# A change to a kernel

A Trainium2 kernel in raw Bass. Each change is traced through the code before it is run; then its result is given, and at the end why.

## The inputs

From the reference program:

~~~python
kernel_name = 'mk_dlrm_tower_d1_rec_r8_98f66c'
~~~

The reference program's inputs, by name, type and shape:

~~~text
r_dense_t: float32 [512, 256]
ids: int32 [512, 26]
tbl_0: float32 [1000, 64]
tbl_1: float32 [1250, 64]
tbl_2: float32 [1000, 64]
tbl_3: float32 [1250, 64]
tbl_4: float32 [125000, 64]
tbl_5: float32 [1250, 64]
tbl_6: float32 [1250, 64]
tbl_7: float32 [125000, 64]
tbl_8: float32 [125000, 64]
tbl_9: float32 [1250, 64]
tbl_10: float32 [1000, 64]
tbl_11: float32 [12500, 64]
tbl_12: float32 [1000, 64]
tbl_13: float32 [1250, 64]
tbl_14: float32 [1000, 64]
tbl_15: float32 [1250, 64]
tbl_16: float32 [1250, 64]
tbl_17: float32 [12500, 64]
tbl_18: float32 [1250, 64]
tbl_19: float32 [1250, 64]
tbl_20: float32 [1250, 64]
tbl_21: float32 [1000, 64]
tbl_22: float32 [1250, 64]
tbl_23: float32 [1000, 64]
tbl_24: float32 [1250, 64]
tbl_25: float32 [1000, 64]
W_top1: float32 [768, 512]
b_top1: float32 [512]
W_top2: float32 [512, 256]
b_top2: float32 [256]
W_top3: float32 [256, 1]
L0_rec_Wd: float32 [128, 256]
L0_rec_gd: float32 [128]
L0_rec_bd: float32 [128]
L0_rec_Ws: float32 [128, 64]
L0_rec_gs: float32 [128]
L0_rec_bs: float32 [128]
L0_rec_Wsi: float32 [32, 26]
L0_rec_gsi: float32 [32]
L0_rec_bsi: float32 [32]
L0_rec_Wl: float32 [512, 528]
L0_rec_gl: float32 [512]
L0_rec_bl: float32 [512]
~~~

## The kernel

This version passes the check below. Parts that the changes do not touch are left out, as marked.

~~~python
from contextlib import ExitStack
import numpy as np
import concourse.bass as bass
from concourse import mybir
B = 512
NF = 26
D = 64
E = 128
P = 32
MAXD, USED = 512, 384
DD = 256
H1, H2 = 512, 256
EPS = 1e-5
BT = 128
ROUNDS = B // BT
TILES = BT * NF // 128
STARTS = [0, 4, 8, 10, 14, 18, 20, 24, TILES]
GROUPS = len(STARTS) - 1
GT = 4
BANK_B = 16
BANKS = BT // BANK_B
PATTERN = 13
HALF = 64
BLK = 4
CHUNKS = 5
QUARTERS = 4
ZB = BT // QUARTERS
ZS = BANK_B // QUARTERS
Z_COPIES = ((0, 3), (3, 6), (6, BANKS))
# ... lines 30 to 48 stand in the diff
    n = BANK_B // 2
    mm, base = m % (BANKS // 2), PATTERN * (m // (BANKS // 2))
    parts = []
    for tt in range(n * NF * mm // HALF, (n * NF * (mm + 1) - 1) // HALF + 1):
        first, last = HALF * tt // NF, (HALF * tt + HALF - 1) // NF
        lo, hi = max(first, n * mm), min(last, n * mm + n - 1)
        parts.append((base + tt, tt, P * (lo - n * mm), P * (hi + 1 - n * mm), lo - first, hi + 1 - first))
    return parts
# ... lines 57 to 59 left out
VEC = {}
# ... lines 61 to 65 left out
def dlrm_tower(nc, tbl, ids, base, ident, vecs, bs_row, ws_t, wsi_rows, places, slots, dense_t, wd_t, wl_chunks, picks, w1, w2, out):
# ... lines 67 to 69 left out
    with ctx:
        def sb(name, shape, dt=fp32):
            return ctx.enter_context(nc.sbuf_tensor(name, shape, dt))
        def ps(name, shape):
            return ctx.enter_context(nc.psum_tensor(name, shape, fp32))
        def sem(name):
            return ctx.enter_context(nc.semaphore(name))
        idx = sb("idx", [128, ROUNDS * TILES], i32)
        idx_base = sb("idx_base", [128, ROUNDS * TILES], i32)
        identity = sb("identity", [128, 128])
# ... lines 80 to 83 left out
        ws_c = sb("ws_c", [128, E])
        wsi = sb("wsi", [128, PATTERN, BLK, P])
# ... lines 86 to 89 left out
        dense = sb("dense", [128, DD // 128, B])
        wd = sb("wd", [128, DD // 128, E])
        wl = sb("wl", [128, CHUNKS, MAXD])
# ... lines 93 to 97 left out
        w_top1 = sb("w_top1", [128, TOPK, H1])
        w_top2 = sb("w_top2", [128, H1 // 128, H2])
        eps = sb("eps", [128, 1])
        def col(name, k=0, n=1):
            at = VEC[name][0] + k
            return vec[:, at:at + n]
# ... lines 104 to 108 left out
        x_t = sb("x_t", [128, B])
        emb = sb("emb", [128, TILES, D])
        emb_t = sb("emb_t", [128, 2, GT // 2, 128])
        u_sq = sb("u_sq", [128, 2, GT, E])
        u_var = sb("u_var", [128, 2, GT])
        u_std = sb("u_std", [128, 2, GT])
        u_rstd = sb("u_rstd", [128, 2, GT])
        u_norm = sb("u_norm", [128, TILES, E])
        y = sb("y", [128, 2, BANK_B, P])
        y_sq = sb("y_sq", [128, 2, BANK_B, P])
# ... lines 119 to 130 stand in the diff
        carrier = sb("carrier", [128, 1])
        l_std = sb("l_std", [128, 1])
        l_rstd = sb("l_rstd", [128, 1])
        l_norm = sb("l_norm", [128, USED])
        l_t = sb("l_t", [128, USED // 128, BT])
# ... lines 136 to 143 stand in the diff
        ws_in, wsi_in, dense_in, wd_in = (sem(n) for n in ("ws_in", "wsi_in", "dense_in", "wd_in"))
        wl_in, pick_in, w1_in, w2_in = (sem(n) for n in ("wl_in", "pick_in", "w1_in", "w2_in"))
        slot_in, placed_mm = sem("slot_in"), sem("placed_mm")
        gb_ready, mix_step, sum_mm, wl_sum_ready, wl_scaled = (
            sem(n) for n in ("gb_ready", "mix_step", "sum_mm", "wl_sum_ready", "wl_scaled"))
        idx_ready = sem("idx_ready")
        gathered = [sem(f"gathered{q}") for q in range(GROUPS)]
        filled = sem("filled")
        ws_step, wsi_step = sem("ws_step"), sem("wsi_step")
        shift_mm, shift_ready, sx_mm, sx_ready = (sem(n) for n in ("shift_mm", "shift_ready", "sx_mm", "sx_ready"))
        x_mm, x_stat, x_aggr, x_root, x_inv, x_norm, x_tr, x_ready = (
            sem(n) for n in ("x_mm", "x_stat", "x_aggr", "x_root", "x_inv", "x_norm", "x_tr", "x_ready"))
        emb_turned, emb_copied = sem("emb_turned"), sem("emb_copied")
        u_mm, u_squared, u_root, u_inv, u_scaled = (
# ... lines 158 to 172 stand in the diff
        def live(g):
            return 0 <= g < STEPS
        def round_at(s, lag):
            r = (s - lag) // GROUPS
            return r if (s - lag) % GROUPS == 0 and 0 <= r < LAST else None
        def due(s, lag):
# ... lines 179 to 197 stand in the diff
        def _(sp):
            sp.dma_start(idx[:, :], ids).then_inc(ids_in, 16)
            sp.dma_start(idx_base[:, :], base).then_inc(base_in, 16)
# ... lines 201 to 203 left out
            sp.dma_start(identity[:, :], ident).then_inc(ident_in, 16)
# ... lines 205 to 232 left out
        def _(pe):
# ... lines 234 to 251 left out
            def sum_dense():
                pe.wait_ge(x_ready, 1)
                pe.wait_ge(filled, 2)
                for r in range(ROUNDS):
                    mm = nc.tensor.matmul(ps_p[:, r:r + 1], x_t[:, BT * r:BT * (r + 1)], rows[:, 0, 0:1],
# ... lines 257 to 266 left out
            def place_sums(c):
                pe.wait_ge(wl_sum_ready, 1)
                pe.wait_ge(slot_in, 16)
                if c == CHUNKS - 1:
                    pe.wait_ge(wl_scaled, CHUNKS - 1)
                nc.tensor.matmul(ps_p[:, :], slot[:, c - (CHUNKS - 2), :], wl_sum[:, :], start=True,
                                 stop=True).then_inc(placed_mm, 1)
            def turn_gathers(g):
                r, q = divmod(g, GROUPS)
                pe.wait_ge(gathered[q], 16 * len(group_tiles(q)) * (r + 1))
# ... lines 277 to 302 stand in the diff
                r, m = divmod(g, BANKS)
                pe.wait_ge(y_scaled, g + 1)
                if m == 0:
                    pe.wait_ge(x_placed, r + 1)
                if m in (start for start, _ in Z_COPIES):
                    wait(pe, z_copied, len(Z_COPIES) * r + z_copy_of(m))
                for b in range(BANK_B * m, BANK_B * (m + 1)):
                    quarter, bb = b % QUARTERS, b // QUARTERS
                    mm = nc.tensor.matmul(ps_z[32 * quarter:32 * quarter + 32, z_cols(bb)], rows[:, b, 2:P + 2],
# ... lines 312 to 333 stand in the diff
                    pe.wait_ge(lt_ready, r + 1)
                for c in chunks:
                    for k in range(TOPK):
                        kd = k - USED // 128
                        mm = nc.tensor.matmul(ps_p[:, BT * c:BT * (c + 1)], w_top1[:, k, 128 * c:128 * (c + 1)],
                                              l_t[:, k, :] if kd < 0 else dense[:, kd, BT * r:BT * (r + 1)],
                                              start=(k == 0), stop=(k == TOPK - 1))
                if chunks[-1] == H1 // 128 - 1:
                    mm.then_inc(h1_mm, 1)
            def top2(r):
                pe.wait_ge(w2_in, 16)
                pe.wait_ge(h1_ready, r + 1)
                for c in range(H2 // 128):
                    for k in range(H1 // 128):
# ... lines 348 to 375 stand in the diff
                                          start=(k == 0), stop=(k == H2 // 128 - 1))
                mm.then_inc(out_mm, 1)
            def step(s):
# ... lines 379 to 396 stand in the diff
                for r, chunks in due_of(s, TOP1):
# ... lines 398 to 403 stand in the diff
                if s == 1:
                    turn_dense()
# ... lines 406 to 417 left out
            pe.wait_ge(ident_in, 16)
            pe.wait_ge(ws_step, 3)
# ... lines 420 to 440 stand in the diff
            act.wait_ge(filled, 1)
            nc.scalar.activation(l_std[:, :], eps[:, :], ACT.Sqrt)
            def root_dense():
                act.wait_ge(x_aggr, ROUNDS)
                nc.scalar.activation(x_std[:, :], x_mean_var[:, :, 1], ACT.Sqrt, bias=eps[:, :]).then_inc(x_root, 1)
            def scale_dense():
                act.wait_ge(vec_in, 16)
                act.wait_ge(x_tr, 1)
                nc.scalar.activation(x_t[:, :], ps_p[:, :], ACT.Identity, bias=col("bd"), scale=col("gd")).then_inc(x_ready, 1)
            def copy_bias_row():
                act.wait_ge(shift_mm, 1)
# ... lines 452 to 470 stand in the diff
                n = len(group_tiles(g % GROUPS))
                act.wait_ge(u_squared, g + 1)
                wait(act, u_inv, g - 1)
                nc.scalar.activation(u_std[:, g % 2, 0:n], u_var[:, g % 2, 0:n], ACT.Sqrt, bias=eps[:, :],
                                     scale=1.0 / E).then_inc(u_root, 1)
            def square_y(g):
                act.wait_ge(y_shifted, g + 1)
                wait(act, y_summed, g - 1)
                nc.scalar.activation(y_sq[:, g % 2, :, :], y[:, g % 2, :, :], ACT.Square).then_inc(y_squared, 1)
            def root_y(g):
                act.wait_ge(y_summed, g + 1)
                wait(act, y_inv, g - 1)
                nc.scalar.activation(y_std[:, g % 2, :], y_var[:, g % 2, :], ACT.Sqrt, bias=eps[:, :],
                                     scale=1.0 / P).then_inc(y_root, 1)
            def place_x(r):
                wait(act, z_mm, BANKS * r)
                nc.scalar.copy(rows[:, :, 1].rearrange("e (s q) -> e s q", q=QUARTERS),
                               x_t[:, BT * r:BT * (r + 1)].rearrange("e (q s) -> e s q", q=QUARTERS)).then_inc(x_placed, 1)
            def copy_z(g):
                r, m = divmod(g, BANKS)
# ... lines 491 to 503 stand in the diff
                width = BT * len(chunks)
                nc.scalar.copy(z_t[:, chunks[0]:chunks[-1] + 1, :],
                               bank[:, 0:width].rearrange("p (k b) -> p k b", b=BT)).then_inc(zt_copied, 1)
            def root_l(r):
                act.wait_ge(l_aggr, r + 1)
                nc.scalar.activation(l_std[:, :], mean_var[:, 1:2], ACT.Sqrt, bias=eps[:, :]).then_inc(l_root, 1)
            def scale_l(r, bank):
                act.wait_ge(l_turned, r + 1)
                wait(act, h1_mm, r)
                for c in range(USED // 128):
                    a = nc.scalar.activation(l_t[:, c, :], bank[:, BT * c:BT * (c + 1)], ACT.Identity, bias=col("bl", c),
                                             scale=col("gl", c))
                a.then_inc(lt_ready, 1)
            def relu1(r):
                act.wait_ge(h1_mm, r + 1)
                wait(act, h2_mm, r)
                for c in range(H1 // 128):
                    a = nc.scalar.activation(h1[:, c, :], ps_p[:, BT * c:BT * (c + 1)], ACT.Relu, bias=col("b1", c))
                a.then_inc(h1_ready, 1)
            def relu2(r):
                act.wait_ge(h2_mm, r + 1)
                for c in range(H2 // 128):
# ... lines 526 to 565 stand in the diff
                if s == 1:
                    scale_dense()
                if s == 2:
                    copy_dense_sums()
                if s == 6:
# ... lines 571 to 593 stand in the diff
            dve.wait_ge(ws_in, 16)
            nc.vector.tensor_reduce(ws_mean[:, :], ws_raw[:, :], AX.X, ALU.add).then_inc(ws_step, 1)
            dve.wait_ge(ws_step, 1)
            nc.vector.tensor_scalar(ws_mean[:, :], ws_mean[:, :], 1.0 / E, None, ALU.mult).then_inc(ws_step, 1)
            dve.wait_ge(ws_step, 2)
            nc.vector.tensor_scalar(ws_c[:, :], ws_raw[:, :], ws_mean[:, :], None, ALU.subtract).then_inc(ws_step, 1)
# ... lines 600 to 649 left out
            def invert_u(g):
                n = len(group_tiles(g % GROUPS))
                dve.wait_ge(u_root, g + 1)
                nc.vector.reciprocal(u_rstd[:, g % 2, 0:n], u_std[:, g % 2, 0:n]).then_inc(u_inv, 1)
            def scale_u(g):
                r, q = divmod(g, GROUPS)
                n, k = len(group_tiles(q)), STARTS[q]
                dve.wait_ge(u_inv, g + 1)
# ... lines 658 to 669 stand in the diff
                dve.wait_ge(y_squared, g + 1)
                wait(dve, y_root, g - 1)
                nc.vector.tensor_reduce(y_var[:, g % 2, :], y_sq[:, g % 2, :, :], AX.X, ALU.add).then_inc(y_summed, 1)
            def invert_y(g):
                dve.wait_ge(y_root, g + 1)
                nc.vector.reciprocal(y_rstd[:, g % 2, :], y_std[:, g % 2, :]).then_inc(y_inv, 1)
            def scale_y(g):
                b0 = BANK_B * (g % BANKS)
                dve.wait_ge(y_inv, g + 1)
                wait(dve, z_mm, g + 1 - BANKS)
# ... lines 680 to 713 stand in the diff
                dve.wait_ge(l_stat, r + 1)
                nc.vector.memset(carrier[:, :], 0.0)
                nc.vector.bn_aggr(mean_var[:, :], stats[:, :]).then_inc(l_aggr, 1)
            def scale_l(r, bank):
                dve.wait_ge(l_root, r + 1)
                nc.vector.reciprocal(l_rstd[:, :], l_std[:, :]).then_inc(l_inv, 1)
# ... lines 720 to 739 stand in the diff
                    norm_dense()
                    scale_dense()
                if s == 1:
                    dve.wait_ge(shift_ready, 1)
                    mix_gsi_bsi()
                if s == 5:
                    scale_wl((0, 1))
                if s == 6:
                    scale_wl((2,))
                if s == 7:
# ... lines 750 to 766 stand in the diff
    half = np.broadcast_to(np.arange(128)[None, :] // HALF, at.shape)
    sample = BANK_B * (t // (BANK_B // 2)) + BANK_B // 2 * half + t % (BANK_B // 2)
    return sample, n
def rows_of_wsi(wsi):
    _, n = stream_rows()
    return np.ascontiguousarray(wsi.T[n[:PATTERN]].transpose(1, 0, 2))
def sample_places():
    out = np.zeros((128, PATTERN, BLK), np.float32)
    for tt in range(PATTERN):
        for r in range(128):
            out[r, tt, (HALF * tt + r % HALF) // NF - HALF * tt // NF] = 1
    return out
# ... lines 779 to 800 stand in the diff
def kernel(**inputs):
    import concourse.bacc as _bacc
    from concourse.bass_utils import run_bass_kernel_spmd as _run
    a = {k: np.asarray(v) for k, v in inputs.items()}
    tables = [a[f"tbl_{f}"] for f in range(NF)]
    starts = np.cumsum([0] + [t.shape[0] for t in tables[:-1]]).astype(np.int32)
    def by_row(x):
        x = x.reshape(ROUNDS, QUARTERS, ZB, NF).transpose(0, 2, 1, 3).reshape(ROUNDS, BT, NF)
# ... lines 809 to 822 left out
    for name, first, own in (("g", a["L0_rec_gsi"], 1), ("b", a["L0_rec_bsi"], 0)):
# ... lines 824 to 826 left out
    wl = np.zeros((128, CHUNKS, MAXD), a["L0_rec_Wl"].dtype)
# ... lines 828 to 861 left out
~~~

## The check

Each version is built for the chip and then run in the instruction-level simulator with its race detector on. The run must end, and the outputs must be finite and agree with the reference within bounds. A version can fail by a data race, a semaphore race, a deadlock, NaN or inf, wrong values, a read of memory that it has not written, or a refusal by the build. The simulator fills memory that was never written with NaN and refuses most reads of bytes that still belong to an earlier tile.

## Change 1, to the kernel above

~~~diff
--- before.py
+++ after.py
@@ -30,19 +30,25 @@
 Z_LAST = {stop - 1: n for n, (start, stop) in enumerate(Z_COPIES)}
 SUMS = P + 2
 TOPK = (USED + DD) // 128
-MIX = 2
-PAIR = MIX + 1
+MIX = 1
+PAIR = 2
 STEPS = ROUNDS * GROUPS
-TURN_Z = PAIR + GROUPS, PAIR + GROUPS + 1
-TURN_PAIRS = {TURN_Z[1] + 1: (0, 1), TURN_Z[1] + 2: (2, 3), TURN_Z[1] + 3: (4,)}
-LAYER = {at + 1: chunks for at, chunks in TURN_PAIRS.items()}
-STATS = max(LAYER) + 1
+LAST = ROUNDS - 1
+SQUARES = [(jb, ib) for jb in range(P // 8) for ib in range(jb, P // 8)]
+Z_AT = [SQUARES.index((jb, jb)) - jb for jb in range(P // 8)]
+Z_ORDER = 3, 2, "sums", 1, 0
+Z_PARTS = len(Z_ORDER)
+Z_READY = 5, 5, 4, 4, 3
+TURN_Z = {GROUPS + 1: Z_ORDER[:3], GROUPS + 2: Z_ORDER[3:]}
+TURN_PAIRS = {GROUPS + 2: (4,), GROUPS + 3: (0, 1, 2, 3)}
+LATE_TURNS = (4,), (2, 3), (0, 1)
+LAYER = {GROUPS + 4: (4, 2), GROUPS + 5: (3, 0, 1)}
+FIRST, FINAL = LATE_TURNS[0][0], LATE_TURNS[-1][-1]
+STATS = GROUPS + 5
 TURN_L = STATS + 1
 TOP1 = {TURN_L + 1: (0, 1), TURN_L + 2: (2, 3)}
-TOP2 = max(TOP1) + 1
-RELU2 = TOP2 + 1
-LAST = ROUNDS - 1
-Z_PACKS = (0, 1), (2, 3, 4)
+RELU1 = TURN_L + 2
+TOP2 = RELU1 + 1
 def group_tiles(q):
     return list(range(STARTS[q], STARTS[q + 1]))
 def bank_parts(m):
@@ -119,12 +125,10 @@
         y_var = sb("y_var", [128, 2, BANK_B])
         y_std = sb("y_std", [128, 2, BANK_B])
         y_rstd = sb("y_rstd", [128, 2, BANK_B])
-        x_sum = sb("x_sum", [128, ROUNDS])
+        x_sum = sb("x_sum", [128, ROUNDS, 2])
         rows = sb("rows", [128, BT, P + 2])
         z_raw = sb("z_raw", [128, ZB, P + 1])
-        z = sb("z", [128, P, P])
-        z_pack = sb("z_pack", [128, CHUNKS * 128])
-        z_sums = sb("z_sums", [128, SUMS])
+        z = sb("z", [128, CHUNKS * 128])
         z_t = sb("z_t", [128, CHUNKS, BT])
         stats = sb("stats", [128, 6])
         mean_var = sb("mean_var", [128, 2])
@@ -136,8 +140,8 @@
         h1 = sb("h1", [128, H1 // 128, BT])
         h2 = sb("h2", [128, H2 // 128, B])
         y_out = sb("y_out", [1, B])
-        ps_u = ps("ps_u", [128, 2, GT, E])
-        ps_y = ps("ps_y", [128, 2, 2, 512])
+        ps_u = ps("ps_u", [128, 2, 2, GT, E])
+        ps_y = ps("ps_y", [128, 2, 512])
         ps_z = ps("ps_z", [128, 512])
         ps_p = ps("ps_p", [128, 512])
         ids_in, base_in, ident_in, vec_in, bs_in = (sem(n) for n in ("ids_in", "base_in", "ident_in", "vec_in", "bs_in"))
@@ -158,15 +162,16 @@
             sem(n) for n in ("u_mm", "u_squared", "u_root", "u_inv", "u_scaled"))
         y_mm, y_shifted, y_squared, y_summed, y_root, y_inv, y_scaled = (
             sem(n) for n in ("y_mm", "y_shifted", "y_squared", "y_summed", "y_root", "y_inv", "y_scaled"))
-        x_placed, z_mm, z_copied, sx_copied, z_ready, z_squared, z_packed = (
-            sem(n) for n in ("x_placed", "z_mm", "z_copied", "sx_copied", "z_ready", "z_squared", "z_packed"))
+        x_placed, z_mm, z_copied, z_ready = (sem(n) for n in ("x_placed", "z_mm", "z_copied", "z_ready"))
         z_turned, zt_copied, l_mm, l_stat, l_aggr, l_root, l_inv, l_scaled, l_turned, lt_ready = (
             sem(n) for n in ("z_turned", "zt_copied", "l_mm", "l_stat", "l_aggr", "l_root", "l_inv", "l_scaled",
                              "l_turned", "lt_ready"))
-        late_h1_mm, late_h1_ready, late_h2_mm, late_h2_ready = (
-            sem(n) for n in ("late_h1_mm", "late_h1_ready", "late_h2_mm", "late_h2_ready"))
         h1_mm, h1_ready, h2_mm, h2_ready, out_mm, out_copied, stored = (
             sem(n) for n in ("h1_mm", "h1_ready", "h2_mm", "h2_ready", "out_mm", "out_copied", "stored"))
+        lt_part = [sem(f"lt_part{c}") for c in range(USED // 128)]
+        late_h1_mm, late_h2_mm = sem("late_h1_mm"), sem("late_h2_mm")
+        h1_part = [sem(f"h1_part{c}") for c in range(H1 // 128)]
+        h2_part = [sem(f"h2_part{c}") for c in range(H2 // 128)]
         def wait(eng, s, n):
             if n > 0:
                 eng.wait_ge(s, n)
@@ -179,19 +184,25 @@
             return round_at(s, lag) is not None
         def due_of(s, table):
             return [(round_at(s, lag), what) for lag, what in table.items() if due(s, lag)]
-        def z_pack_of(c):
-            return next(n for n, chunks in enumerate(Z_PACKS) if c in chunks)
         def z_copy_of(m):
             return next(n for n, (start, stop) in enumerate(Z_COPIES) if start <= m < stop)
         def z_cols(slot):
             at = (P + 1) * (slot - ZS * Z_COPIES[z_copy_of(slot // ZS)][0])
             return slice(at, at + P + 1)
+        def z_rows(jb):
+            whole = z[:, :]
+            return bass.AP(whole.tensor, whole.offset + 64 * Z_AT[jb], [list(whole.ap[0]), [8, 8], [64, P // 8], [1, 8]])
+        def z_of_sums():
+            whole = z[:, :]
+            at = 64 * SQUARES.index((2, 2)) + 32
+            return bass.AP(whole.tensor, whole.offset + at, [list(whole.ap[0]), [128, 2], [8, 4], [1, 4]])
         def h1_bank(c):
-            return (ps_u[:, 0, 0, :], ps_u[:, 1, 0, :], ps_y[:, 1, 1, 0:BT], ps_z[:, 0:BT])[c]
-        def h2_bank(c):
-            return ps_y[:, c, 1 - c, 0:BT]
-        def y_bank(g):
-            return ps_y[:, g % 2, :, 0:BANK_B // 2 * P]
+            return (ps_u[:, 1, 0, 0, :], ps_u[:, 1, 1, 0, :], ps_y[:, 0, 0:BT], ps_z[:, 0:BT])[c]
+        def late_turn_bank(n):
+            return (ps_u[:, 0, 0, :, :], ps_u[:, 0, 1, :, :], ps_p[:, :].rearrange("p (k e) -> p k e", e=E))[n].rearrange(
+                "p k e -> p (k e)")
+        def late_bank(c):
+            return (ps_u[:, 0, 0, 0, :], ps_u[:, 0, 1, 0, :], ps_p[:, 0:BT])[c]
         LAYER_K, DENSE_K = tuple(range(USED // 128)), tuple(range(USED // 128, TOPK))
         block = ctx.enter_context(nc.Block())
         @block.sync
@@ -277,26 +288,25 @@
                 wait(pe, u_scaled, g - 1)
                 wait(pe, emb_copied, g)
                 for i, k in enumerate(group_tiles(q)[::2]):
-                    mm = nc.tensor.transpose(ps_u[:, 0, 2 + i, :],
+                    mm = nc.tensor.transpose(ps_u[:, g % 2, 0, 2 + i, :],
                                              emb[:, k:k + 2, :].rearrange("p k d -> p (k d)"), identity[:, :])
                 mm.then_inc(emb_turned, 1)
             def project(g):
                 pe.wait_ge(emb_copied, g + 1)
-                wait(pe, u_scaled, g)
                 for i in range(len(group_tiles(g % GROUPS)) // 2):
                     for half in range(2):
                         rows_of = slice(D * half, D * (half + 1))
-                        mm = nc.tensor.matmul(ps_u[:, half, i, :], emb_t[rows_of, g % 2, i, :], ws_c[rows_of, :],
+                        mm = nc.tensor.matmul(ps_u[:, g % 2, half, i, :], emb_t[rows_of, g % 2, i, :], ws_c[rows_of, :],
                                               start=True, stop=True)
                 mm.then_inc(u_mm, 1)
             def mix_features(g):
                 pe.wait_ge(u_scaled, g + 1)
-                wait(pe, y_shifted, g - 1)
+                wait(pe, y_shifted, g)
                 parts = bank_parts(g % BANKS)
                 for n, (tile, tt, lo, hi, b0, b1) in enumerate(parts):
                     for w in range(2):
                         rows_of = slice(HALF * w, HALF * (w + 1))
-                        mm = nc.tensor.matmul(ps_y[:, g % 2, w, lo:hi], u_norm[rows_of, tile, :], wsi[rows_of, tt, b0:b1, :],
+                        mm = nc.tensor.matmul(ps_y[:, w, lo:hi], u_norm[rows_of, tile, :], wsi[rows_of, tt, b0:b1, :],
                                               start=(n == 0), stop=(n == len(parts) - 1), skip_group_check=True)
                 mm.then_inc(y_mm, 1)
             def pairs(g):
@@ -312,22 +322,26 @@
                                           rows[:, b, 0:P + 1], start=True, stop=True)
                 mm.then_inc(z_mm, 1)
             def turn_pairs(r, chunks, bank):
-                pe.wait_ge(z_packed, len(Z_PACKS) * r + z_pack_of(chunks[-1]) + 1)
+                pe.wait_ge(z_ready, Z_PARTS * r + max(Z_READY[c] for c in chunks))
                 for i, c in enumerate(chunks):
-                    mm = nc.tensor.transpose(bank[:, BT * i:BT * (i + 1)], z_pack[:, 128 * c:128 * (c + 1)], identity[:, :])
+                    mm = nc.tensor.transpose(bank[:, BT * i:BT * (i + 1)], z[:, 128 * c:128 * (c + 1)], identity[:, :])
                 mm.then_inc(z_turned, 1)
             def interaction_layer(r, chunks, bank):
                 for c in chunks:
-                    if c == 0:
+                    if c == FIRST:
                         pe.wait_ge(wl_scaled, CHUNKS)
-                    mm = nc.tensor.matmul(bank, z_t[:, c, :], wl[:, c, :], start=(c == 0), stop=(c == CHUNKS - 1))
-                if chunks[-1] == CHUNKS - 1:
+                    mm = nc.tensor.matmul(bank, z_t[:, c, :], wl[:, c, :], start=(c == FIRST), stop=(c == FINAL))
+                if chunks[-1] == FINAL:
                     mm.then_inc(l_mm, 1)
             def turn_layer(r, bank):
                 pe.wait_ge(l_scaled, r + 1)
                 for c in range(USED // 128):
                     mm = nc.tensor.transpose(bank[:, BT * c:BT * (c + 1)], l_norm[:, 128 * c:128 * (c + 1)], identity[:, :])
                 mm.then_inc(l_turned, 1)
+            def late_turn_layer():
+                for c in range(USED // 128):
+                    pe.wait_ge(l_scaled, LAST + c + 1)
+                    nc.tensor.transpose(late_bank(c), l_norm[:, 128 * c:128 * (c + 1)], identity[:, :]).then_inc(l_turned, 1)
             def top1(r, chunks):
                 if chunks[0] == 0:
                     pe.wait_ge(w1_in, 16)
@@ -348,28 +362,31 @@
                         mm = nc.tensor.matmul(ps_p[:, BT * c:BT * (c + 1)], w_top2[:, k, 128 * c:128 * (c + 1)],
                                               h1[:, k, :], start=(k == 0), stop=(k == H1 // 128 - 1))
                 mm.then_inc(h2_mm, 1)
-            def late_top1(ks, chunks=range(H1 // 128)):
-                if ks[0] == DENSE_K[0]:
-                    pe.wait_ge(u_scaled, STEPS)
-                    pe.wait_ge(y_shifted, STEPS)
-                    pe.wait_ge(z_copied, len(Z_COPIES) * (ROUNDS if chunks[-1] == 3 else 0))
-                else:
-                    pe.wait_ge(lt_ready, ROUNDS)
-                for c in chunks:
-                    for k in ks:
-                        kd = k - USED // 128
-                        mm = nc.tensor.matmul(h1_bank(c), w_top1[:, k, 128 * c:128 * (c + 1)],
-                                              l_t[:, k, :] if kd < 0 else dense[:, kd, BT * LAST:BT * ROUNDS],
-                                              start=(k == DENSE_K[0]), stop=(k == LAYER_K[-1]))
-                    if ks[-1] == LAYER_K[-1]:
-                        mm.then_inc(late_h1_mm, 1)
+            def late_top1_dense():
+                pe.wait_ge(u_scaled, STEPS)
+                pe.wait_ge(y_shifted, STEPS)
+                for c in range(H1 // 128):
+                    if c == H1 // 128 - 1:
+                        pe.wait_ge(z_copied, len(Z_COPIES) * ROUNDS)
+                    for k in DENSE_K:
+                        nc.tensor.matmul(h1_bank(c), w_top1[:, k, 128 * c:128 * (c + 1)],
+                                         dense[:, k - USED // 128, BT * LAST:BT * ROUNDS], start=(k == DENSE_K[0]), stop=False)
+            def late_top1():
+                for k in LAYER_K:
+                    pe.wait_ge(lt_part[k], 1)
+                    for c in range(H1 // 128):
+                        mm = nc.tensor.matmul(h1_bank(c), w_top1[:, k, 128 * c:128 * (c + 1)], l_t[:, k, :], start=False,
+                                              stop=(k == LAYER_K[-1]))
+                        if k == LAYER_K[-1]:
+                            mm.then_inc(late_h1_mm, 1)
             def late_top2():
                 for k in range(H1 // 128):
-                    pe.wait_ge(late_h1_ready, k + 1)
+                    pe.wait_ge(h1_part[k], 1)
                     for c in range(H2 // 128):
-                        mm = nc.tensor.matmul(h2_bank(c), w_top2[:, k, 128 * c:128 * (c + 1)], h1[:, k, :],
+                        mm = nc.tensor.matmul(late_bank(c), w_top2[:, k, 128 * c:128 * (c + 1)], h1[:, k, :],
                                               start=(k == 0), stop=(k == H1 // 128 - 1))
-                mm.then_inc(late_h2_mm, 1)
+                        if k == H1 // 128 - 1:
+                            mm.then_inc(late_h2_mm, 1)
             def output(b0, b1):
                 for k in range(H2 // 128):
                     mm = nc.tensor.matmul(ps_p[0:1, b0:b1], col("w3", k), h2[:, k, b0:b1],
@@ -379,18 +396,15 @@
                 if live(s):
                     turn_gathers(s)
                 for r, chunks in due_of(s, TURN_PAIRS):
-                    pe.wait_ge(u_scaled, min(s - 1, STEPS))
-                    turn_pairs(r, chunks, ps_u[:, 1, 2:4, :].rearrange("p a b -> p (a b)"))
-                if live(s - 1):
-                    project(s - 1)
-                if live(s - MIX):
-                    mix_features(s - MIX)
-                if live(s - PAIR):
-                    pairs(s - PAIR)
+                    if chunks != (4,):
+                        pe.wait_ge(zt_copied, len(TURN_PAIRS) * r + 1)
+                    elif r > 0:
+                        pe.wait_ge(h2_ready, r)
+                    else:
+                        pe.wait_ge(wl_scaled, CHUNKS)
+                    turn_pairs(r, chunks, ps_p[:, :])
                 for r, chunks in due_of(s, LAYER):
-                    if chunks[0] == 0:
-                        wait(pe, h2_ready, r)
-                    pe.wait_ge(zt_copied, len(TURN_PAIRS) * r + chunks[0] // 2 + 1)
+                    pe.wait_ge(zt_copied, len(TURN_PAIRS) * (r + 1))
                     interaction_layer(r, chunks, ps_p[:, :])
                 if due(s, TURN_L):
                     turn_layer(round_at(s, TURN_L), ps_p[:, :])
@@ -398,6 +412,12 @@
                     top1(r, chunks)
                 if due(s, TOP2):
                     top2(round_at(s, TOP2))
+                if live(s):
+                    project(s)
+                if live(s - MIX):
+                    mix_features(s - MIX)
+                if live(s - PAIR):
+                    pairs(s - PAIR)
                 if s == 0:
                     project_dense((2, 3))
                     bias_row()
@@ -420,21 +440,20 @@
             project_dense((0, 1))
             for s in range(STEPS + PAIR):
                 step(s)
-            top1(LAST - 1, (0, 1, 2, 3))
-            turn_pairs(LAST, (0, 1, 2, 3), ps_y[:, 0, 0, :])
-            turn_pairs(LAST, (4,), ps_y[:, 0, 1, :])
-            for c in range(CHUNKS):
-                pe.wait_ge(zt_copied, len(TURN_PAIRS) * LAST + c // 4 + 1)
-                interaction_layer(LAST, (c,), ps_y[:, 1, 0, :])
-            top2(LAST - 1)
-            late_top1(DENSE_K)
-            turn_layer(LAST, ps_y[:, 0, 0, :])
+            late_top1_dense()
             pe.wait_ge(h2_ready, LAST)
+            for n, chunks in enumerate(LATE_TURNS):
+                turn_pairs(LAST, chunks, late_turn_bank(n))
+            for n, chunks in enumerate(LATE_TURNS):
+                pe.wait_ge(zt_copied, len(TURN_PAIRS) * LAST + n + 1)
+                interaction_layer(LAST, chunks, ps_y[:, 1, :])
             output(0, BT * LAST)
-            late_top1(LAYER_K)
+            pe.wait_ge(out_copied, 1)
+            late_turn_layer()
+            late_top1()
             late_top2()
-            pe.wait_ge(late_h2_ready, 1)
-            pe.wait_ge(out_copied, 1)
+            for c in range(H2 // 128):
+                pe.wait_ge(h2_part[c], 1)
             output(BT * LAST, B)
         @block.scalar
         def _(act):
@@ -452,19 +471,19 @@
                 nc.scalar.copy(shift[:, :, :], ps_z[:, 0:P].unsqueeze(1).broadcast_to([128, BANK_B // 2, P])).then_inc(shift_ready, 1)
             def copy_dense_sums():
                 act.wait_ge(sx_mm, 1)
-                nc.scalar.copy(x_sum[:, :], ps_p[:, 0:ROUNDS]).then_inc(sx_ready, 1)
+                nc.scalar.copy(x_sum[:, :, 0], ps_p[:, 0:ROUNDS]).then_inc(sx_ready, 1)
             def copy_weights_of_sums():
                 act.wait_ge(sum_mm, CHUNKS)
                 nc.scalar.copy(wl_sum[:, :], ps_p[0:SUMS, :]).then_inc(wl_sum_ready, 1)
             def copy_gathers(g):
                 n = len(group_tiles(g % GROUPS)) // 2
                 act.wait_ge(emb_turned, g + 1)
-                wait(act, u_mm, g)
-                nc.scalar.copy(emb_t[:, g % 2, 0:n, :], ps_u[:, 0, 2:2 + n, :]).then_inc(emb_copied, 1)
+                wait(act, u_mm, g - 1)
+                nc.scalar.copy(emb_t[:, g % 2, 0:n, :], ps_u[:, g % 2, 0, 2:2 + n, :]).then_inc(emb_copied, 1)
             def square_u(g):
                 act.wait_ge(u_mm, g + 1)
                 for k in range(len(group_tiles(g % GROUPS))):
-                    a = nc.scalar.activation(u_sq[:, g % 2, k, :], ps_u[:, k % 2, k // 2, :], ACT.Square,
+                    a = nc.scalar.activation(u_sq[:, g % 2, k, :], ps_u[:, g % 2, k % 2, k // 2, :], ACT.Square,
                                              accum_out=u_var[:, g % 2, k:k + 1])
                 a.then_inc(u_squared, 1)
             def root_u(g):
@@ -491,13 +510,10 @@
                 n = z_copy_of(m)
                 act.wait_ge(z_mm, g + 1)
                 if n == 0:
-                    wait(act, z_ready, 2 * r)
+                    wait(act, z_ready, Z_PARTS * r)
                 slots = slice(ZS * Z_COPIES[n][0], ZS * Z_COPIES[n][1])
                 width = (slots.stop - slots.start) * (P + 1)
                 nc.scalar.copy(z_raw[:, slots, :], ps_z[:, 0:width].rearrange("p (b j) -> p b j", j=P + 1)).then_inc(z_copied, 1)
-                if m == BANKS - 1:
-                    wait(act, z_packed, len(Z_PACKS) * r)
-                    nc.scalar.copy(z_sums[:, P:P + 1], x_sum[:, r:r + 1]).then_inc(sx_copied, 1)
             def copy_pairs(r, n, chunks, bank):
                 act.wait_ge(z_turned, len(TURN_PAIRS) * r + n + 1)
                 wait(act, l_mm, r)
@@ -526,40 +542,40 @@
                     a = nc.scalar.activation(h2[:, c, BT * r:BT * (r + 1)], ps_p[:, BT * c:BT * (c + 1)],
                                              ACT.Relu, bias=col("b2", c))
                 a.then_inc(h2_ready, 1)
-            def relu1_late():
-                act.wait_ge(h2_mm, LAST)
-                for c in range(H1 // 128):
-                    act.wait_ge(late_h1_mm, c + 1)
-                    nc.scalar.activation(h1[:, c, :], h1_bank(c), ACT.Relu, bias=col("b1", c)).then_inc(late_h1_ready, 1)
-            def relu2_late():
-                act.wait_ge(late_h2_mm, 1)
-                for c in range(H2 // 128):
-                    a = nc.scalar.activation(h2[:, c, BT * LAST:], h2_bank(c), ACT.Relu, bias=col("b2", c))
-                a.then_inc(late_h2_ready, 1)
+            def late_scale_l(c):
+                act.wait_ge(l_turned, LAST + c + 1)
+                nc.scalar.activation(l_t[:, c, :], late_bank(c), ACT.Identity, bias=col("bl", c),
+                                     scale=col("gl", c)).then_inc(lt_part[c], 1)
+            def late_relu1(c):
+                act.wait_ge(late_h1_mm, c + 1)
+                nc.scalar.activation(h1[:, c, :], h1_bank(c), ACT.Relu, bias=col("b1", c)).then_inc(h1_part[c], 1)
+            def late_relu2(c):
+                act.wait_ge(late_h2_mm, c + 1)
+                nc.scalar.activation(h2[:, c, BT * LAST:], late_bank(c), ACT.Relu, bias=col("b2", c)).then_inc(h2_part[c], 1)
             def step(s):
                 if live(s):
                     copy_gathers(s)
                 for r, chunks in due_of(s, TURN_PAIRS):
-                    copy_pairs(r, chunks[0] // 2, chunks, ps_u[:, 1, 2:4, :].rearrange("p a b -> p (a b)"))
-                if due(s, TOP2):
-                    relu1(round_at(s, TOP2))
-                if due(s, RELU2):
-                    relu2(round_at(s, RELU2))
-                if live(s - 1):
-                    square_u(s - 1)
-                    root_u(s - 1)
+                    copy_pairs(r, 0 if chunks == (4,) else 1, chunks, ps_p[:, :])
+                if live(s):
+                    square_u(s)
+                    root_u(s)
+                if due(s, RELU1):
+                    relu1(round_at(s, RELU1))
+                if live(s - MIX):
+                    square_y(s - MIX)
                 if due(s, STATS):
                     root_l(round_at(s, STATS))
-                if live(s - MIX):
-                    square_y(s - MIX)
+                if due(s, TURN_L):
+                    scale_l(round_at(s, TURN_L), ps_p[:, :])
                 if s % GROUPS == PAIR - 1 and live(s):
                     place_x(s // GROUPS)
                 if live(s - PAIR) and (s - PAIR) % BANKS in Z_LAST:
                     copy_z(s - PAIR)
-                if due(s, TURN_L):
-                    scale_l(round_at(s, TURN_L), ps_p[:, :])
                 if live(s - MIX):
                     root_y(s - MIX)
+                if due(s, TOP2):
+                    relu2(round_at(s, TOP2))
                 if s == 0:
                     root_dense()
                     copy_bias_row()
@@ -571,23 +587,23 @@
                     copy_weights_of_sums()
             for s in range(STEPS + PAIR):
                 step(s)
-            copy_pairs(LAST, 0, (0, 1, 2, 3), ps_y[:, 0, 0, :])
-            copy_pairs(LAST, 1, (4,), ps_y[:, 0, 1, :])
-            relu1(LAST - 1)
-            relu2(LAST - 1)
+            for n, chunks in enumerate(LATE_TURNS):
+                copy_pairs(LAST, n, chunks, late_turn_bank(n))
             root_l(LAST)
-            scale_l(LAST, ps_y[:, 0, 0, :])
             act.wait_ge(out_mm, 1)
             nc.scalar.copy(y_out[:, 0:BT * LAST], ps_p[0:1, 0:BT * LAST]).then_inc(out_copied, 1)
-            relu1_late()
-            relu2_late()
+            late_scale_l(0)
+            late_scale_l(2)
+            late_relu1(0)
+            late_relu1(2)
+            late_relu2(0)
             act.wait_ge(out_mm, 2)
             nc.scalar.copy(y_out[:, BT * LAST:], ps_p[0:1, BT * LAST:]).then_inc(out_copied, 1)
         @block.vector
         def _(dve):
             nc.vector.memset(eps[:, :], EPS).then_inc(filled, 1)
             nc.vector.memset(rows[:, :, 0], 1.0).then_inc(filled, 1)
-            nc.vector.memset(z_sums[:, P + 1:], 1.0).then_inc(filled, 1)
+            nc.vector.memset(x_sum[:, :, 1], 1.0).then_inc(filled, 1)
             dve.wait_ge(ids_in, 16)
             dve.wait_ge(base_in, 16)
             nc.vector.tensor_tensor(idx[:, :], idx[:, :], idx_base[:, :], ALU.add).then_inc(idx_ready, 1)
@@ -658,12 +674,12 @@
                 wait(dve, y_mm, BANKS * (r - 1) + last_bank(q) + 1)
                 rstd = u_rstd[:, g % 2, 0:n].rearrange("p (i h) -> p h i", h=2)
                 nc.vector.tensor_tensor(u_norm[:, k:k + n, :].rearrange("p (i h) e -> p h i e", h=2),
-                                        ps_u[:, :, 0:n // 2, :],
+                                        ps_u[:, g % 2, :, 0:n // 2, :],
                                         rstd.unsqueeze(3).broadcast_to([128, 2, n // 2, E]), ALU.mult).then_inc(u_scaled, 1)
             def shift_y(g):
                 dve.wait_ge(y_mm, g + 1)
                 wait(dve, y_scaled, g - 1)
-                nc.vector.scalar_tensor_tensor(y[:, g % 2, :, :].rearrange("e (w b) p -> e w (b p)", w=2), y_bank(g), col("gs"),
+                nc.vector.scalar_tensor_tensor(y[:, g % 2, :, :].rearrange("e (w b) p -> e w (b p)", w=2), ps_y[:, :, 0:BANK_B // 2 * P], col("gs"),
                                                shift[:, :, :].rearrange("e b p -> e (b p)").unsqueeze(1).broadcast_to([128, 2, BANK_B // 2 * P]),
                                                ALU.mult, ALU.add).then_inc(y_shifted, 1)
             def sum_y(g):
@@ -680,34 +696,22 @@
                 nc.vector.tensor_tensor(rows[:, b0:b0 + BANK_B, 2:P + 2],
                                         y[:, g % 2, :, :], y_rstd[:, g % 2, :].unsqueeze(2).broadcast_to([128, BANK_B, P]),
                                         ALU.mult).then_inc(y_scaled, 1)
-            def turn_z(r, n):
-                if n == 0:
+            def turn_z(r, part):
+                if part == Z_ORDER[0]:
                     dve.wait_ge(z_copied, len(Z_COPIES) * (r + 1))
-                j = P // 2 * n
-                a = nc.vector.transpose(z[:, j:j + P // 2, :], z_raw[:, :, 1 + j:1 + j + P // 2].rearrange("p b j -> p j b"))
-                if n == 1:
-                    wait(dve, z_packed, len(Z_PACKS) * r)
-                    a = nc.vector.transpose(z_sums[:, 0:P], z_raw[:, :, 0])
-                a.then_inc(z_ready, 1)
-            def pack_z(r, n):
-                def squares(first, step, n):
-                    s = z[:, :, :]
-                    return bass.AP(s.tensor, s.offset + first, [list(s.ap[0]), [step, n], [P, 8], [1, 8]])
-                def packed(c, n):
-                    return z_pack[:, 128 * c:128 * (c + n)].rearrange("b (s j i) -> b s j i", j=8, i=8)
-                dve.wait_ge(z_ready, 2 * r + n + 1)
-                wait(dve, z_turned, len(TURN_PAIRS) * r)
-                if n == 0:
-                    nc.vector.tensor_copy(z_pack[:, 0:256].rearrange("b (j i) -> b j i", j=16),
-                                          z[:, 0:16, 16:32]).then_inc(z_packed, 1)
+                    wait(dve, z_turned, len(TURN_PAIRS) * r)
+                elif part == "sums":
+                    dve.wait_ge(z_ready, Z_PARTS * r + 2)
+                    dve.wait_ge(sx_ready, 1)
                 else:
-                    nc.vector.tensor_copy(packed(2, 1), squares(8, 16 * P + 16, 2))
-                    nc.vector.tensor_copy(packed(3, 2), squares(0, 8 * P + 8, 4)).then_inc(z_squared, 1)
-                    dve.wait_ge(sx_copied, r + 1)
-                    dve.wait_ge(z_squared, r + 1)
-                    nc.vector.tensor_copy(z_pack[:, 384:640].rearrange("b (s k) -> b s k", s=4)[:, :, 56:63],
-                                          z_sums[:, 0:28].rearrange("b (s k) -> b s k", s=4))
-                    nc.vector.tensor_copy(z_pack[:, 432:432 + SUMS - 28], z_sums[:, 28:SUMS]).then_inc(z_packed, 1)
+                    dve.wait_ge(z_ready, Z_PARTS * r + Z_ORDER.index(part) - (1 if part == 1 else 0))
+                if part == "sums":
+                    nc.vector.transpose(z_of_sums(), z_raw[:, :, 0])
+                    at = 64 * SQUARES.index((2, 2)) + 24
+                    nc.vector.tensor_copy(z[:, at:at + 2], x_sum[:, r, :]).then_inc(z_ready, 1)
+                else:
+                    nc.vector.transpose(z_rows(part), z_raw[:, :, 1 + 8 * part:9 + 8 * part].rearrange(
+                        "p b j -> p j b")).then_inc(z_ready, 1)
             def stats_l(r, bank):
                 dve.wait_ge(l_mm, r + 1)
                 nc.vector.bn_stats(stats[:, :], bank).then_inc(l_stat, 1)
@@ -720,20 +724,40 @@
                 dve.wait_ge(l_inv, r + 1)
                 nc.vector.tensor_scalar(l_norm[:, :], bank[:, 0:USED], mean_var[:, 0:1], l_rstd[:, :], ALU.subtract,
                                         ALU.mult).then_inc(l_scaled, 1)
+            def late_scale_l(bank):
+                dve.wait_ge(l_root, LAST + 1)
+                nc.vector.reciprocal(l_rstd[:, :], l_std[:, :]).then_inc(l_inv, 1)
+                dve.wait_ge(l_inv, LAST + 1)
+                for c in range(USED // 128):
+                    nc.vector.tensor_scalar(l_norm[:, 128 * c:128 * (c + 1)], bank[:, 128 * c:128 * (c + 1)], mean_var[:, 0:1],
+                                            l_rstd[:, :], ALU.subtract, ALU.mult).then_inc(l_scaled, 1)
+            def late_place_l(c):
+                dve.wait_ge(l_turned, LAST + c + 1)
+                nc.vector.tensor_scalar(l_t[:, c, :], late_bank(c), col("gl", c), col("bl", c), ALU.mult,
+                                        ALU.add).then_inc(lt_part[c], 1)
+            def late_relu1(c):
+                dve.wait_ge(late_h1_mm, c + 1)
+                nc.vector.tensor_scalar(h1[:, c, :], h1_bank(c), col("b1", c), 0.0, ALU.add, ALU.max).then_inc(h1_part[c], 1)
+            def late_relu2(c):
+                dve.wait_ge(late_h2_mm, c + 1)
+                nc.vector.tensor_scalar(h2[:, c, BT * LAST:], late_bank(c), col("b2", c), 0.0, ALU.add,
+                                        ALU.max).then_inc(h2_part[c], 1)
             def step(s):
+                if live(s - MIX):
+                    shift_y(s - MIX)
+                if live(s):
+                    invert_u(s)
+                    scale_u(s)
+                if live(s - MIX):
+                    sum_y(s - MIX)
                 if due(s, STATS):
                     stats_l(round_at(s, STATS), ps_p[:, :])
+                for r, parts in due_of(s, TURN_Z):
+                    for part in parts:
+                        turn_z(r, part)
                 if live(s - MIX):
-                    shift_y(s - MIX)
-                if live(s - 1):
-                    invert_u(s - 1)
-                    scale_u(s - 1)
-                if live(s - MIX):
-                    sum_y(s - MIX)
-                for n, lag in enumerate(TURN_Z):
-                    if due(s, lag):
-                        turn_z(round_at(s, lag), n)
-                        pack_z(round_at(s, lag), n)
+                    invert_y(s - MIX)
+                    scale_y(s - MIX)
                 if due(s, STATS):
                     scale_l(round_at(s, STATS), ps_p[:, :])
                 if s == 0:
@@ -750,17 +774,17 @@
                     scale_wl_beside_sums(3)
                 if s == 9:
                     scale_wl_beside_sums(4)
-                if live(s - MIX):
-                    invert_y(s - MIX)
-                    scale_y(s - MIX)
             place_wsi()
             for s in range(STEPS + PAIR):
                 step(s)
-            for n in range(2):
-                turn_z(LAST, n)
-                pack_z(LAST, n)
-            stats_l(LAST, ps_y[:, 1, 0, :])
-            scale_l(LAST, ps_y[:, 1, 0, :])
+            for part in Z_ORDER:
+                turn_z(LAST, part)
+            stats_l(LAST, ps_y[:, 1, :])
+            late_scale_l(ps_y[:, 1, :])
+            late_place_l(1)
+            late_relu1(1)
+            late_relu1(3)
+            late_relu2(1)
 def stream_rows():
     at = HALF * np.arange(TILES)[:, None] + np.arange(128)[None, :] % HALF
     t, n = at // NF, at % NF
@@ -779,22 +803,16 @@
 def sum_slots():
     out = np.zeros((SUMS, 2, 128), np.float32)
     for n in range(SUMS):
-        s, j, i = (n // 7, 7, n % 7) if n < 28 else (0, 6, n - 28)
+        c, j, i = (n // 16, 4 + n % 16 // 4, n % 4) if n < P else (0, 3, n - P)
         assert j > i
-        out[n, s // 2, 64 * (s % 2) + 8 * j + i] = 1
+        out[n, c, 64 + 8 * j + i] = 1
     return out
 def pair_rows():
     of = np.full((CHUNKS, 128, 3), -1)
     for c in range(CHUNKS):
         for k in range(128):
-            if c < 2:
-                j, i1 = 8 * c + k // 16, 16 + k % 16
-            else:
-                s, j, i1 = k // 64, k // 8 % 8, k % 8
-                if c == 2:
-                    j, i1 = j + 16 * s, i1 + 8 + 16 * s
-                else:
-                    j, i1 = j + 8 * (2 * (c - 3) + s), i1 + 8 * (2 * (c - 3) + s)
+            jb, ib = SQUARES[2 * c + k // 64]
+            j, i1 = 8 * jb + k // 8 % 8, 8 * ib + k % 8
             if j <= i1:
                 of[c, k] = i1 + 1, j, (i1 + 1) * i1 // 2 + j
     return of
~~~

### Trace

1. The diff in order:
 - Constants: MIX 1, PAIR 2, SQUARES and the Z tables, new lags for turn, layer, stats, top1, relu1 and top2.
 - SBUF: `x_sum` gains a column; `z` becomes [128, 640] and replaces z, z_pack and z_sums.
 - PSUM: `ps_u` is doubled, `ps_y` is halved.
 - Semaphores: z_squared, z_packed, sx_copied, late_h1_ready and late_h2_ready go; lt_part, h1_part and h2_part are added.
 - Helpers: z_rows, z_of_sums, late_turn_bank, late_bank.
 - PE: turn_gathers, project, mix_features, turn_pairs, the layer order, late stages, step order.
 - ACT: copies, the order in step, late halves.
 - DVE: turn_z replaces turn_z plus pack_z, late halves, step order.
 - Host: sum_slots, pair_rows.

2. PSUM space. `ps_u` is 2*2*4*128*4 = 8192 bytes, four banks; `ps_y` is two, `ps_z` one, `ps_p` one. That is eight of eight.

3. Does the z layout agree with the host tables? SQUARES has 10 entries, and 640/64 = 10. Z_AT = 0, 3, 5, 6, so part 0 writes slots 0-3, part 1 slots 3-6, part 2 slots 5-8, part 3 slots 6-9. In order 3, 2, 1, 0 the last writer of each slot is its proper row block. The sums land in slots 7 and 9, rows 4-7, columns 0-3, below the diagonal. `at` is 64*7+24, row 3, columns 0-1. sum_slots gives 64+8j+i in chunks 3 and 4, whose second squares are 7 and 9, and (0, 3, n-P) for the last two. `x_sum[:, r, :]` holds the x sum and then 1. The values agree.

4. Do the overlapping DVE writes have waits? Part 2 waits for 5r+1, sums for 5r+2, part 1 for 5r+3-1 = 5r+2, part 0 for 5r+4. Part 1 may run beside sums, but slots 3-6 and 7, 9 are disjoint. Z_READY for chunk 4 (slots 8, 9) is 3, for chunks 2 and 3 it is 4, for 0 and 1 it is 5. These match the last writers. Reuse is covered by `wait(dve, z_turned, len(TURN_PAIRS) * r)`, and z_raw by ACT's `wait(act, z_ready, Z_PARTS * r)`.

5. ps_u. turn_gathers(g) writes half g%2 after `wait(pe, u_scaled, g - 1)`, so scale_u(g-2) has read it; square_u(g-2) precedes that through u_root. project(g) waits for emb_copied g+1, so ACT's read of the shared bank is over. emb_t[g%2] was read by project(g-2), and ACT waits for u_mm g-1. Closed.

6. Does MIX = 1 outrun the data? bank_parts: m=0 needs tiles 0-3, m=1 3-6, m=2 6-9, m=3 9-12, m=4 13-16, m=5 16-19, m=6 19-22, m=7 22-25. STARTS supplies up to 3, 7, 9, 13, 17, 19, 23, 25. u_scaled g+1 suffices. The single ps_y is protected by `wait(pe, y_shifted, g)`.

7. Is `shift` written before shift_y(0)? That call now heads DVE step 1, ahead of `dve.wait_ge(shift_ready, 1)`. It waits for y_mm 1. PE issues mix(0) after project(1), which waits for emb_copied 2, raised by copy_gathers(1) on ACT, after copy_bias_row in ACT step 0. The Trainium skill's PSUM page states that the ScalarE queue is strict FIFO, so the copy precedes that increment. The chain orders the read.

8. The same call reads `col("gs")`. Is vec_in waited for by then? ACT's printed wait is in scale_dense at the end of step 1, after copy_gathers(1), so it does not lie on that chain. DVE's preparatory lines are left out, place_wsi, norm_dense and mix_gsi_bsi among them. This stays an uncertainty and is not a shown fault.

9. ps_p over a round, by lag: turn (4,) 10, turn (0-3) 11, layer 12 and 13, stats 13, turn_layer 14, top1 15 and 16, top2 17. Modulo 8 these are 2, 3, 4, 5, 6, 7, 0, 1, so rounds do not overlap. At lag 10 PE waits for h2_ready r, or for wl_scaled 5 in round 0, after the set-up use; lag 11 waits for zt_copied 2r+1; lag 12 for 2(r+1). turn_layer waits for l_scaled, top1 for lt_ready, top2 for h1_ready. The layer starts at chunk 4 and stops at chunk 1, matching FIRST and FINAL. Round 2 has top2 at step 33, the last step.

10. Deadlock? At step 8r+9, DVE turn_z needs z_copied 3(r+1) from ACT's copy_z(8r+7), which needs PE pairs(8r+7), which needs y_scaled from DVE's preceding step. place_x there needs z_mm 8(r+1), the same pairs. At step 8r+13, root_l needs l_aggr, and DVE reaches stats_l after sum_y, which needs square_y, placed before root_l. DVE's scale_l follows invert_y, which needs root_y, after root_l on ACT; root_l needs no later DVE work. No cycle.

11. Late PE. late_top1_dense opens groups in ps_u[1] (two banks), ps_y bank 0 and ps_z after u_scaled 32, y_shifted 32 and z_copied 12. Late turns use ps_u[0] and ps_p, the latter after h2_ready 3. The late layer uses ps_y bank 1. No other matmul enters the open groups' banks, so first_mm elsewhere does not clear their bits. Counts: z_turned 6+n+1, zt_copied 7, 8, 9, l_mm 4.

12. Late counts. l_scaled goes from 3 to 4, 5, 6 and late_turn_layer waits for exactly those; l_turned likewise. late_bank(0) and (1) were emptied by zt_copied 7 and 8, and late_bank(2) = ps_p after out_copied 1. The l_t overwrite lacks an h1_mm wait, but l_turned 4 comes from PE after top1(2), and matmuls complete in program order. late_top2 rewrites late_bank(0) and (1) after lt_part[0] and [1]; the second output follows lt_part[2], which closes ps_p. ACT handles 0 and 2, DVE 1 and 3, each on its own bank and semaphore.

13. Operands. The new tensor_scalar forms take [128, 1] pointers or one pointer and an immediate, with one PSUM input each. The transposes work from SBUF to SBUF on 32-wide blocks; the output pattern is split in four dimensions over the same element count (256, or 32 for the sums). Whether the builder insists on equal shapes the Trainium skill does not say.

14. Weighing. No printed line shows a certain fault. The riskiest new access is shift_y(0) at step 1: its read of `shift` is closed by emb_copied through `pe.wait_ge(emb_copied, g + 1)`, while its read of vec rests on left-out DVE lines. The split transpose output is the second doubt. The forecast is a pass.

Verdict before the run: it passes the check (chance of passing: 66 in 100).

### Result

The version read memory that it had not written, or went out of bounds.

~~~text
RuntimeError: Attempt to read data for sbuf tensor x_t (id: 35) accessed memory that's uninitialized
~~~

## Trying a fix

The message names `x_t`, SBUF id 35, read before any write. Its only printed writer is ACT's `scale_dense`, called last in step 1. The copy in `place_x(0)` reads its first 128 columns when `s % GROUPS == PAIR - 1`. With `PAIR = 3` that was step 2; `PAIR = 2` makes it step 1, earlier in ACT's own order than the writer. Nothing in `place_x` waits for `x_ready`. The repair must put the write first and order the read after it. Calling `scale_dense` just before `place_x` keeps `PAIR`; a wait alone would deadlock ACT. `shift_y(0)` has likewise moved from step 2 to step 1 and reads `col("gs")` without a printed wait, as step 8 of the trace noted, so it gets a `vec_in` wait.

~~~diff
--- before.py
+++ after.py
@@ -503,4 +503,5 @@
                                      scale=1.0 / P).then_inc(y_root, 1)
             def place_x(r):
+                act.wait_ge(x_ready, 1)
                 wait(act, z_mm, BANKS * r)
                 nc.scalar.copy(rows[:, :, 1].rearrange("e (s q) -> e s q", q=QUARTERS),
@@ -569,4 +570,6 @@
                 if due(s, TURN_L):
                     scale_l(round_at(s, TURN_L), ps_p[:, :])
+                if s == 1:
+                    scale_dense()
                 if s % GROUPS == PAIR - 1 and live(s):
                     place_x(s // GROUPS)
@@ -580,6 +583,4 @@
                     root_dense()
                     copy_bias_row()
-                if s == 1:
-                    scale_dense()
                 if s == 2:
                     copy_dense_sums()
@@ -678,4 +679,5 @@
                                         rstd.unsqueeze(3).broadcast_to([128, 2, n // 2, E]), ALU.mult).then_inc(u_scaled, 1)
             def shift_y(g):
+                dve.wait_ge(vec_in, 16)
                 dve.wait_ge(y_mm, g + 1)
                 wait(dve, y_scaled, g - 1)
~~~

ACT now writes `x_t` and waits for `x_ready` 1 before copying it. `scale_dense` needs `x_tr` from `turn_dense`, which PE issues after `mix_features(0)`; that needs no later ACT work, and `pairs(0)` waits for `x_placed` only in step 2. No count or space total changes. The remaining risk lies in what the early stop hid: the split transposes of `turn_z`, and the set-up use of `ps_p` on left-out lines near step 10. A pass is likelier than not. Chance of passing: 70 in 100.

The patched version passed the check.

The pass confirms that writing and awaiting `x_t` before `place_x` cures the fault; the patched version was not run on a chip. The body of `turn_dense` is left out, so the try's claim that it raises `x_tr` and needs no later ACT work rested on lines not printed; the patched run ended, so no deadlock followed. `root_y(0)` now stands behind `scale_dense`, hence behind PE's `turn_dense`. The `vec_in` hunk was not tested alone and may be redundant, since the left-out DVE lines may already wait. `shift_y(0)` could also take a direct `shift_ready` wait.

## Why change 1 failed

The rule comes from the code and the message: a read issued before the only write finds unwritten bytes. One step of lag had protected it; `wait(act, z_mm, BANKS * r)` emits nothing at r = 0.

A chip would be harmed too (not run): `place_x(0)` would copy stale SBUF into `rows[:, :, 1]`, and `pairs` multiplies that for the first round. Nothing later rewrites it for that round.

The trace in hindsight. Step 10 came nearest. It said "place_x there needs z_mm 8(r+1), the same pairs" and took `place_x` only as a possible deadlock, at s = 8r+9. It did not trace the first trip, s = 1 with r = 0, and no step asked who writes `x_t` before it. Step 1 listed `PAIR 2` without its uses. The printed lines sufficed: `if s % GROUPS == PAIR - 1 and live(s):` above `if s == 1:` / `scale_dense()`, and `if n > 0:` in `wait`.

Step 14 therefore named the wrong access as riskiest, and its sentence "No printed line shows a certain fault" is false. Step 7 is not shown false, but part of it is inferred: strict FIFO queues on ScalarE are stated, but completion of `copy_bias_row` before a later increment is an inference. The Trainium skill's page "VectorE: DVE Perf Modes" warns that same-engine order does not make a read after a write safe, and cites a ScalarE accumulator output too; this speaks for `act.wait_ge(x_ready, 1)` beside the moved call.

The patched version waits for `vec_in` in `shift_y`, which closes the doubt of step 8 and leaves the chain of step 7 as it was. No run shows either as a fault.

To carry over. When a pipeline lag such as `PAIR` shrinks, list every call scheduled by it and run its first trip against one-off set-up placed by a literal step number, including where each stands within the step and which waits vanish at r = 0.
